# A change to a kernel

A Trainium2 kernel in raw Bass. Each change is traced through the code before it is run; then its result is given, and at the end why.

## The inputs

From the reference program:

~~~python
kernel_name = 'mk_flamingo_gated_d1_seqx_r4_ca9f71'
~~~

The reference program's inputs, by name, type and shape:

~~~text
x: float32 [4, 512, 256]
ctx_512: float32 [4, 1601, 128]
g_xattn: float32 [1]
g_ffn: float32 [1]
L0_xattn_Wk: float32 [256, 256]
L0_xattn_bk: float32 [256]
L0_xattn_Wq: float32 [256, 256]
L0_xattn_bq: float32 [256]
L0_xattn_Wv: float32 [256, 256]
L0_xattn_bv: float32 [256]
L0_xattn_Wck: float32 [128, 256]
L0_xattn_bck: float32 [256]
L0_xattn_Wcq: float32 [256, 256]
L0_xattn_bcq: float32 [256]
L0_xattn_Wcv: float32 [128, 256]
L0_xattn_bcv: float32 [256]
L0_xattn_Wp: float32 [256, 256]
L0_xattn_bp: float32 [256]
L0_ffn_sg: float32 [704, 256]
L0_ffn_su: float32 [704, 256]
L0_ffn_sd: float32 [256, 704]
L0_ffn_rg: float32 [7, 704, 256]
L0_ffn_ru: float32 [7, 704, 256]
L0_ffn_rd: float32 [7, 256, 704]
L0_ffn_wr: float32 [7, 256]
L0_ffn_rb: float32 [7]
~~~

## The kernel

This version passes the check below. Parts that the changes do not touch are left out, as marked.

~~~python
from contextlib import ExitStack
import numpy as np
import concourse.bass as bass
from concourse import mybir
F32 = mybir.dt.float32
BF16 = mybir.dt.bfloat16
U32 = mybir.dt.uint32
ACT = mybir.ActivationFunctionType
ALU = mybir.AluOpType
AX_X = mybir.AxisListType.X
P = 128
B, T, C = 4, 512, 256
TC, CC = 1601, 128
H, D = 16, 16
NB = 4
NU = B * H
TT = T // P
NT = B * TT
# ... lines 19 to 21 left out
NE, I = 7, 704
# ... lines 23 to 26 left out
IT = len(CUTS)
WE = 4 * I + IT * C
# ... lines 29 to 34 left out
SCALE = float(D) ** -0.5
EPS = 1e-5
LOW = -1e30
KROWS = 6 * D
MROWS = 2
VW = 32
NSEL = D + 1
# ... lines 42 to 44 left out
MAX_PIECES = [("cross", qt, j) for qt in range(TT) for j in range(NCH)] + [("tail",), ("pair",), ("self", 2), ("self", 3)]
NMAX = len(MAX_PIECES)
X, Y = True, False
GROUPS = [[(X, 0, 0), (X, 1, 512)], [(X, 2, 0), (Y, 0, 512)], [(Y, 1, 0), (Y, 3, 384), (Y, 2, 512)],
          [(X, 3, 0), (X, 4, 512)], [(X, 5, 0), (X, 6, 512)], [(X, 7, 0), (X, 8, 512)],
          [(X, 9, 0), (X, 10, 512)], [(X, 11, 0), (X, 12, 512)]]
BUFFER = [0, 1, 2, 3, 4, 1, 5, 3]
BUF_AT = [0, 1024, 2048, 2816, 3840, 4864]
# ... lines 53 to 59 left out
WHERE = {(c, kt): BUF_AT[BUFFER[g]] + c0 for g, grp in enumerate(GROUPS) for c, kt, c0 in grp}
NR = 3
# ... lines 62 to 75 left out
def run_steps(eng, step):
    step(0, 0, False, True, True)
    with eng.Fori(0, NU // NR - 1) as i:
        for r in range(NR):
            step(i * NR + (r + 1), (r + 1) % NR, True, True, True)
    for u in range(NR * (NU // NR - 1) + 1, NU):
        step(u, u % NR, True, u + 1 < NU, u + 2 < NU)
PREP_CHUNKS = [(0, 401), (401, 801), (801, 1201), (1201, 1601)]
def width(cross, kt):
    return T if cross else T - kt * P
PE_ORDER = schedule()
def program(nc, a):
    ctx = ExitStack()
    with ctx:
        def sb(name, shape, dt=F32):
            return ctx.enter_context(nc.sbuf_tensor(name, shape, dt))
        def sem(name):
            return ctx.enter_context(nc.semaphore(name))
        q_parts = nc.dram_tensor("q_parts", (NU, D, 3, 2 * T), BF16, kind="Internal").ap()
        k_parts = nc.dram_tensor("k_parts", (NU, D, 3, T + TC), BF16, kind="Internal").ap()
        xn_rows = nc.dram_tensor("xn_rows", (NTOK, C), F32, kind="Internal").ap()
        y_rows = nc.dram_tensor("y_rows", (TOP * NTOK + P, C), F32, kind="Internal").ap()
        ps = ctx.enter_context(nc.psum_tensor("ps", [P, 7, 512], F32))
        ps7 = ctx.enter_context(nc.psum_tensor("ps7", [P, 512], F32))
        x = sb("x", [P, NT, C])
# ... lines 101 to 108 stand in the diff
        for part, n in parts:
            place[part] = (end, end + n)
            end += n
        arena = sb("arena", [P, max(end, (NE + 1) * WE)])
        def region(part):
            return arena[:, place[part][0]:place[part][1]]
# ... lines 115 to 121 stand in the diff
        ident = sb("ident", [P, P])
        masks = region("qst")[:, 0:4 * P]
        sel = sb("sel", [P, 2 * NSEL])
        wq = region("wq").rearrange("p (w k c) -> p w k c", w=3, k=2)
        wck = region("wck")
        wv = region("wv").rearrange("p (k c) -> p k c", k=2)
        wcv = region("wcv")
        wp = sb("wp", [P, 2, C])
        bqk = sb("bqk", [P, 4, 2])
        bv = sb("bv", [P, 3, C])
        gates = sb("gates", [P, 2])
        tg = sb("tg", [P, 2])
        wr = sb("wr", [P, 2, NE])
        rb = sb("rb", [P, E8])
        desc = sb("desc", [P, E8])
        st = sb("st", [P, NT, 6])
# ... lines 138 to 140 left out
        work = sb("work", [P, 3 * 1024])
        cut = work[:, :].bitcast(BF16).rearrange("p (b i t) -> p b i t", b=NB, i=3)
        res = region("res").rearrange("p (b t) -> p b t", b=NB)
        qst = region("qst").bitcast(BF16).rearrange("p (r i t) -> p r i t", r=NR, i=2)
        kst = region("kst").bitcast(BF16).rearrange("p (r t) -> p r t", r=NR)
        vst = region("vst").rearrange("p (r t w) -> p r t w", r=NR, t=VT)
        pr = big[:, 0:BUF_END]
        mx = sb("mx", [P, TT, NCH + 1])
        mneg = sb("mneg", [P, 2, TT])
        mparts = sb("mparts", [P, 2, TT, MROWS], BF16)
        osb = work[:, 2 * T:3 * T]
        rsum = sb("rsum", [P, TT, 2])
        yb = sb("yb", [P, 1, TT, 2, D])
# ... lines 154 to 165 left out
        rt_end = [(NE - 1) * WE]
        def rt(*shape):
# ... lines 168 to 170 left out
            assert rt_end[0] <= NE * WE
# ... lines 172 to 178 left out
        before, ones, slot_of, bounds, below, tile_no, tile_begin, result_row, spare_row = [
            rconst[:, c0:c1] for c0, c1 in ROUTE_AT]
# ... lines 181 to 185 left out
        reached = rt(NSLOT, NE - 1)
# ... lines 187 to 199 left out
        weights = arena[:, 0:(NE + 1) * WE].rearrange("p (e w) -> p e w", e=NE + 1)
        wgs, wus = [weights[:, SHARED, 2 * I * j:2 * I * (j + 1)].rearrange("p (k i) -> p k i", k=2) for j in range(2)]
        wds = weights[:, SHARED, 4 * I:WE].rearrange("p (i c) -> p i c", i=IT)
        sg = shared[:, 0:2 * T].rearrange("p (b t) -> p b t", b=2)
        hT = [work[:, :].rearrange("p (i t) -> p i t", i=IT),
              shared[:, 2 * T:2 * T + IT * T].rearrange("p (i t) -> p i t", i=IT)]
        xg = wp
        yt = bv
        xgT = work[:, 0:4 * P].rearrange("p (b k t) -> p b k t", b=2, k=2)
        gate_s = work[:, 4 * P:4 * P + I].rearrange("p (c i) -> p c i", c=2)
        hid = work[:, 4 * P + I:4 * P + 2 * I].rearrange("p (c i) -> p c i", c=2)
        hidT = work[:, 4 * P + 2 * I:4 * P + 2 * I + IT * P].rearrange("p (i t) -> p i t", i=IT)
# ... lines 212 to 219 stand in the diff
        S = {n: sem(n) for n in names}
        scr = [S[f"scr{i}"] for i in range(NB)]
        stack = [S[f"stack{i}"] for i in range(NR)]
        gathered = [S["gathered0"], S["gathered1"]]
        back_in = [S[f"back{b}"] for b in range(B)]
        block = ctx.enter_context(nc.Block())
        early_loads = [
            (wck, a["Wck"]), (wcv, a["Wcv"]), (bqk[:, :, :], a["bqk"]), (bv[:, :, :], a["bvp"]),
            (ctxT[:, 0:TC], a["ctxT"][:, 0:TC]),
        ]
        EARLY = 16 * len(early_loads)
        weight_loads = [
            (ident[:, :], a["ident"]), (masks, a["masks"]), (sel[:, :], a["sel"]), (desc[:, :], a["desc"]),
# ... lines 233 to 237 left out
            (gates[:, :], a["gates"]),
            (wr[:, :, :], a["wrT"].rearrange("(k p) e -> p k e", p=P)), (rb[:, :], a["rb"]),
            (ctxT[:, TC:B * TC], a["ctxT"][:, TC:B * TC]),
        ]
        LOADED = 16 * len(weight_loads)
        pieces = []
        for b in range(B):
            context = [("split", b, 3, hf, c0, c1) for hf in range(2) for c0, c1 in PREP_CHUNKS]
            context += [("value", b, t) for t in range(TT, VT)]
            tokens = [("turn", b, k) for k in range(2)]
            tokens += [("split", b, t, hf, 0, T) for t in range(3) for hf in range(2)]
            tokens += [("value", b, t) for t in range(TT)]
            pieces += context + tokens
        split_of = {}
        for n, p in enumerate(pieces):
# ... lines 253 to 258 stand in the diff
            u0 = b * H + hf * (H // 2)
            return dst[u0:u0 + H // 2, :, :, at + c0:at + c1].rearrange("u d i c -> (u d) i c")
        def place_of(t):
            return (0, 1, 2) if t < 2 else (2, 1, 0)
        @block.sync
        def _(sp):
            sp.dma_start(x[:, :, :], a["x"].rearrange("(t p) c -> p t c", p=P)).then_inc(S["x_loaded"], 16)
            for dst, src in early_loads:
# ... lines 267 to 281 stand in the diff
                    sp.dma_start(qst[d0:d1, r, :, :].rearrange("p i t -> p (i t)"),
# ... lines 283 to 291 stand in the diff
                    stack_loads(i * NR + (NR + r), r)
            sp.wait_ge(S["qk_done"], (NU - NR) * NG)
            stack_loads(NU - 1, (NU - 1) % NR)
# ... lines 295 to 306 stand in the diff
                sp.dma_start(xn_rows[b * T:(b + 1) * T].rearrange("(t p) c -> p t c", p=P),
                             xn[:, b * TT:(b + 1) * TT, :]).then_inc(S["rows_out"], 16)
            sp.wait_ge(S["routed"], 1)
            sp.dma_start(weights[:, NE - 1, :], a["experts"][NE - 1]).then_inc(S["routed_load"], 16)
            sp.wait_ge(S["scattered"], 16 * NSLOT)
            for b in range(B):
                for k in range(TOP):
                    r0 = k * NTOK + b * T
                    sp.dma_start(results[k][:, b * TT:(b + 1) * TT, :],
                                 y_rows[r0:r0 + T].rearrange("(t p) c -> p t c", p=P)).then_inc(back_in[b], 16)
            for b in range(B):
                sp.wait_ge(S["x2_ready"], NT + TT * (b + 1))
                sp.dma_start(a["out"].rearrange("(t p) c -> p t c", p=P)[:, b * TT:(b + 1) * TT, :],
                             x[:, b * TT:(b + 1) * TT, :]).then_inc(S["stored"], 16)
            sp.wait_ge(S["stored"], 16 * B)
        @block.tensor
        def _(pe):
            def layer_turn(bank, b, k):
                for t in range(TT):
                    mm = pe.transpose(bank[:, t * P:(t + 1) * P], xn[:, b * TT + t, k * P:(k + 1) * P], ident[:, :])
                return mm
            pe.wait_ge(S["early"], EARLY)
            for n, p in enumerate(pieces):
                bk = ps[:, n % 7, :]
# ... lines 331 to 333 left out
                if p[0] == "turn":
                    if p[2] == 0:
                        pe.wait_ge(S["loaded"], LOADED)
                        pe.wait_ge(S["ln_done"], TT * (b + 1))
                    mm = layer_turn(bk, b, p[2])
                elif p[0] == "split":
                    _, _, t, hf, c0, c1 = p
                    if t < 3:
                        pe.wait_ge(S["prep_freed"], turn_end[b])
                        for k in range(2):
                            mm = pe.matmul(bk, wq[:, t, k, hf * P:(hf + 1) * P], xnT[:, k, b * T:(b + 1) * T],
                                           start=(k == 0), stop=(k == 1))
                    else:
                        mm = pe.matmul(bk[:, 0:c1 - c0], wck[:, hf * P:(hf + 1) * P],
                                       ctxT[:, b * TC + c0:b * TC + c1], start=True, stop=True)
                else:
                    t = p[2]
                    if t < TT:
                        for k in range(2):
                            mm = pe.matmul(bk[:, 0:C], xnT[:, k, b * T + t * P:b * T + (t + 1) * P], wv[:, k, :],
                                           start=(k == 0), stop=(k == 1))
                    else:
                        k0 = (t - TT) * P
                        kn = min(P, TC - k0)
                        mm = pe.matmul(bk[0:kn, 0:C], ctxT[:, b * TC + k0:b * TC + k0 + kn], wcv[:, :],
                                       start=True, stop=True)
                mm.then_inc(S["prep_mm"], 1)
            def max_piece(v, r, c):
                out = ps[:, 4 + c % 2, :]
# ... lines 363 to 367 left out
                if kind == "cross":
                    _, qt, j = MAX_PIECES[c]
                    mm = pe.matmul(out, qx[:, qt * P:(qt + 1) * P],
                                   kst[0:KROWS, r, T + j * CHUNK:T + (j + 1) * CHUNK], start=True, stop=True)
                elif kind == "tail":
                    for qt in range(TT):
# ... lines 374 to 386 left out
            def score(u, r, g, i):
                cross, kt, c0 = GROUPS[g][i]
                bk = ps[:, 2 * (g % 2) + c0 // 512, :]
# ... lines 390 to 400 left out
            def values(u, r, i):
                batch, half = divmod(i, 2)
                pe.wait_ge(S["exp_done"], u * NG + (AFTER[batch] + 1))
                for cross, kt in BATCHES[batch]:
# ... lines 405 to 410 left out
                    for q, b0, b1 in tiles:
                        if b0 >= b1:
                            continue
                        c0 = WHERE[cross, kt] + b0 - first
                        mm = pe.matmul(ps[32 * q:32 * q + VW, 6, b0:b1], vst[0:kn, r, TT + kt if cross else kt, :],
                                       pr[0:kn, c0:c0 + b1 - b0],
# ... lines 417 to 419 left out
            def max_rows(v):
                pe.wait_ge(S["m_split"], v + 1)
                for i in range(2):
                    for t in range(TT):
# ... lines 424 to 426 left out
                mm.then_inc(S["rows_tr"], 1)
            def step(u, r, prev, nxt, nxt2):
                for item in PE_ORDER:
                    if item[0] == "score":
                        g = item[1]
                        if item[2] == 0:
                            if g == 0:
                                pe.wait_ge(S["rows_ready"], u * 2 + 2)
# ... lines 435 to 437 left out
                    elif item[0] == "values":
                        if item[1] < 0 and prev:
                            values(u - 1, (r - 1) % NR, NPV + item[1])
                        elif item[1] >= 0:
                            if item[1] == 0:
                                pe.wait_ge(S["v_ready"], u + 1)
                                if prev:
                                    pe.wait_ge(S["o_evac"], u)
# ... lines 446 to 448 left out
                    elif item[0] == "rows" and nxt:
                        if prev:
                            pe.wait_ge(S["y_parts"], u)
                        max_rows(u + 1)
                    elif item[0] == "max":
                        c = item[1]
                        if c < HALF and nxt:
                            max_piece(u + 1, (r + 1) % NR, c + HALF)
                        elif c >= HALF and nxt2:
                            if c == HALF:
                                r2 = (r + 2) % NR
                                pe.wait_ge(stack[r2], (u + 2 - r2) * 32 + 96)
                            max_piece(u + 2, (r + 2) % NR, c - HALF)
            def norm(u):
                for t in range(TT):
                    mm = pe.matmul(ps7[:, t * 2 * NSEL:(t + 1) * 2 * NSEL], osb[:, t * P:(t + 1) * P], sel[:, :],
                                   start=True, stop=True)
                mm.then_inc(S["norm_mm"], 1)
            pe.wait_ge(S["prep_freed"], len(pieces))
            pe.wait_ge(S["pool_chain"], 6)
# ... lines 469 to 471 left out
                max_piece(0, 0, c)
            pe.wait_ge(stack[1], 96)
            for c in range(HALF):
                max_piece(1, 1, c)
            max_rows(0)
            run_steps(pe, step)
            for i in range(3):
                values(NU - 1, (NU - 1) % NR, NPV - 3 + i)
# ... lines 480 to 507 stand in the diff
                                   start=(k == 0), stop=(k == 1))
            mm.then_inc(S["logits_mm"], 1)
            def shared_up(tb):
                for it, (i0, m) in enumerate(CUTS):
                    k0 = tb * IT + it
                    if k0 >= 2:
                        pe.wait_ge(S["h_done"], k0 - 1)
                    for j, w in enumerate((wgs, wus)):
                        for k in range(2):
                            mm = pe.matmul(ps[0:m, 2 * (k0 % 2) + j, :], w[:, k, i0:i0 + m],
                                           xnT[:, k, tb * T:(tb + 1) * T], start=(k == 0), stop=(k == 1))
                    mm.then_inc(S["up_mm"], 1)
            def shared_down(tb):
# ... lines 521 to 523 left out
                for t in range(TT):
                    out = ps[:, 4 + t // 2, (t % 2) * C:(t % 2 + 1) * C]
                    for it, (i0, m) in enumerate(CUTS):
# ... lines 527 to 529 left out
            def count_tokens():
                pe.wait_ge(S["took_ready"], 1)
                flat = took.rearrange("p t e -> p (t e)")
                out = ps[:, 6, :]
# ... lines 534 to 548 left out
            def turn_rows(i, b, bank=5):
                pe.wait_ge(gathered[b], (i - b) * 8 + 16)
                for k in range(2):
                    mm = pe.transpose(ps[:, bank, k * P:(k + 1) * P], xg[:, b, k * P:(k + 1) * P], ident[:, :])
                mm.then_inc(S["turned"], 1)
            def up(i, b, e):
                pe.wait_ge(S["xT_ready"], i + 1)
                for c in range(2):
                    for j in range(2):
                        for k in range(2):
                            o = (2 * j + k) * I + c * CH
                            mm = pe.matmul(ps[:, 2 * c + j, 0:CH], xgT[:, b, k, :], weights[:, bass.ds(e, 1), o:o + CH],
                                           start=(k == 0), stop=(k == 1))
                    mm.then_inc(S["up2_mm"], 1)
            def down(i, e):
# ... lines 564 to 566 left out
                for it, (i0, m) in enumerate(CUTS):
                    o = 4 * I + it * C
                    mm = pe.matmul(ps[:, 4, 0:C], hidT[0:m, it, :], weights[0:m, bass.ds(e, 1), o:o + C],
                                   start=(it == 0), stop=(it == IT - 1))
                mm.then_inc(S["down2_mm"], 1)
            def turn_hidden(i):
                for c in range(2):
                    pe.wait_ge(S["h2_done"], i * 2 + (c + 1))
                    bank = ps[:, 6, :] if c == 0 else ps7
                    for n, (i0, m) in enumerate(CUTS[3 * c:3 * c + 3]):
                        mm = pe.transpose(bank[0:m, n * P:(n + 1) * P], hid[:, c, i0 - c * CH:i0 - c * CH + m], ident[:, :])
                    mm.then_inc(S["h_turned"], 1)
            def expert_of(i):
                return pe.value_load(tile_expert[0:1, bass.ds(i, 1)], min_val=0, max_val=NE - 1)
# ... lines 581 to 600 left out
            pe.wait_ge(S["routed_load"], 16 * NE)
            up(0, 0, expert_of(0))
            pe.wait_ge(S["acc_done"], B)
# ... lines 604 to 611 left out
        def _(act):
            act.wait_ge(S["std_ready"], 1)
            act.activation(sd[:, :], sd[:, :], ACT.Sqrt).then_inc(S["sqrt_done"], 1)
            def first_part(n):
                _, b, t, hf, c0, c1 = pieces[n]
                s = split_of[n]
                act.wait_ge(S["prep_mm"], n + 1)
                if s >= NB:
                    act.wait_ge(scr[s % NB], 16 * (s // NB))
                act.activation(cut[:, s % NB, place_of(t)[0], 0:c1 - c0], ps[:, n % 7, 0:c1 - c0], ACT.Identity,
                               bias=bqk[:, t, hf:hf + 1]).then_inc(S["hi_done"], 1)
            def second_part(n):
                _, b, t, hf, c0, c1 = pieces[n]
                s = split_of[n]
# ... lines 626 to 631 stand in the diff
            for n, n_next in zip(splits, splits[1:]):
                first_part(n_next)
                second_part(n)
            second_part(splits[-1])
            def rows(v, r):
                act.wait_ge(S["rows_tr"], v + 1)
                for i in range(2):
                    p0 = 64 + 32 * i
                    act.activation(qst[KROWS:KROWS + MROWS, r, i, :], ps7[p0:p0 + MROWS, :], ACT.Copy
                                   ).then_inc(S["rows_ready"], 1)
            def sums_out(u):
                act.wait_ge(S["pv_done"], u * NPV)
                act.activation(osb[:, :], ps[:, 6, :], ACT.Copy).then_inc(S["o_evac"], 1)
            def step(u, r, prev, nxt, nxt2):
                for g in range(NG):
                    act.wait_ge(S["qk_done"], u * NG + (g + 1))
                    if prev or FREED[g] > 0:
                        act.wait_ge(S["pv_done"], u * NPV + FREED[g])
                    n = sum(width(c, kt) for c, kt, _ in GROUPS[g])
                    c0 = BUF_AT[BUFFER[g]]
                    act.activation(pr[:, c0:c0 + n],
                                   ps[:, 2 * (g % 2):2 * (g % 2) + 2, :].rearrange("p b n -> p (b n)")[:, 0:n],
                                   ACT.Exp, scale=SCALE).then_inc(S["exp_done"], 1)
                    if g == 2 and prev:
                        sums_out(u)
                    if g == 6 and nxt:
                        rows(u + 1, (r + 1) % NR)
# ... lines 659 to 667 stand in the diff
                for it, (i0, m) in enumerate(CUTS):
                    k0 = tb * IT + it
                    act.wait_ge(S["up_mm"], k0 + 1)
                    if k0 >= 2:
                        act.wait_ge(S["h_done"], k0 - 1)
                    else:
                        act.wait_ge(S["rows_out"], 16 * B)
                    act.activation(sg[0:m, k0 % 2, :], ps[0:m, 2 * (k0 % 2), :], ACT.Silu).then_inc(S["silu_done"], 1)
            shared_silu(0)
            act.wait_ge(S["counts_mm"], 1)
            act.activation(counts.rearrange("p t e -> p (t e)"), ps[:, 6, 0:(NT + 1) * E8], ACT.Copy).then_inc(S["counts_out"], 1)
# ... lines 679 to 681 left out
            act.activation(table, ps7[:, 0:NSLOT], ACT.Copy).then_inc(S["table_out"], 1)
            shared_silu(3)
            def turn(i):
                for c in range(2):
                    act.wait_ge(S["up2_mm"], i * 2 + (c + 1))
                    act.activation(gate_s[:, c, :], ps[:, 2 * c, 0:CH], ACT.Silu).then_inc(S["silu2_done"], 1)
                for c in range(2):
                    act.wait_ge(S["h_turned"], i * 2 + (c + 1))
                    bank = ps[:, 6, :] if c == 0 else ps7
                    m = CUTS[2][1]
                    act.activation(hidT[:, 3 * c:3 * c + 2, :].rearrange("p i t -> p (i t)"), bank[:, 0:2 * P], ACT.Copy)
                    act.activation(hidT[0:m, 3 * c + 2, :], bank[0:m, 2 * P:3 * P], ACT.Copy).then_inc(S["hT_ready"], 1)
# ... lines 694 to 697 left out
        def _(pool):
            pool.memset(v_all[:, :, VT - 1, :], 0.0).then_inc(S["pool_chain"], 1)
            pool.wait_ge(S["pool_chain"], 1)
            pool.memset(vst[:, :, :, D + 1:VW], 0.0).then_inc(S["pool_chain"], 1)
            pool.wait_ge(S["pool_chain"], 2)
            pool.memset(vst[:, :, :, D:D + 1], 1.0).then_inc(S["pool_chain"], 1)
            pool.wait_ge(S["pool_chain"], 3)
            pool.memset(kst[0:KROWS, :, T + TC:T + CPAD], 0.0).then_inc(S["pool_chain"], 1)
            pool.wait_ge(S["pool_chain"], 4)
            pool.memset(kst[KROWS:KROWS + MROWS, :, 0:T + TC], 1.0).then_inc(S["pool_chain"], 1)
            pool.wait_ge(S["pool_chain"], 5)
            pool.memset(kst[KROWS:KROWS + MROWS, :, T + TC:T + CPAD], 0.0).then_inc(S["pool_chain"], 1)
            pool.wait_ge(S["pool_chain"], 6)
            for n, p in enumerate(pieces):
                if p[0] != "split":
                    continue
                _, b, t, hf, c0, c1 = p
                s = split_of[n]
                w = c1 - c0
                if s:
                    pool.wait_ge(S["split_done"], s)
                pool.wait_ge(S["mid_done"], s + 1)
                pool.tensor_tensor(cut[:, s % NB, place_of(t)[2], 0:w], res[:, s % NB, 0:w],
                                   cut[:, s % NB, place_of(t)[1], 0:w], ALU.subtract).then_inc(S["split_done"], 1)
            def value_copy(v, r):
# ... lines 723 to 731 stand in the diff
                        pool.wait_ge(S["pv_done"], u * NPV)
                    value_copy(u + 1, (r + 1) % NR)
                    pool.wait_ge(S["v_ready"], u + 2)
                if prev:
                    head_output(u)
                    pool.wait_ge(S["y_done"], u)
# ... lines 738 to 743 stand in the diff
                if i >= 2:
                    pool.wait_ge(S["turned"], i - 1)
                pool.indirect_dma_start(out=xg[:, i % 2, :], out_offset=None, in_=xn_rows,
                                        in_offset=bass.IndirectOffsetOnAxis(slot_table[:, i, 0:1], 0)
                                        ).then_inc(gathered[i % 2], 16)
            def scatter(i):
                if i:
                    pool.wait_ge(S["scattered"], i * 16)
                pool.wait_ge(S["y_ready"], i + 1)
                pool.indirect_dma_start(out=y_rows, out_offset=bass.IndirectOffsetOnAxis(slot_table[:, i, 1:2], 0),
                                        in_=yt[:, i % 2, :], in_offset=None).then_inc(S["scattered"], 16)
            pool.wait_ge(S["rows_out"], 16 * B)
# ... lines 756 to 758 left out
            for i in range(NSLOT):
                if i + 2 < NSLOT:
                    gather(i + 2)
                scatter(i)
        @block.vector
        def _(dve):
            chain = [0]
            def link(ins):
# ... lines 767 to 776 stand in the diff
                dve.tensor_scalar(sd[:, :], mv[:, :, 1], EPS, None, ALU.add).then_inc(S["std_ready"], 1)
                dve.wait_ge(S["sqrt_done"], k)
                link(dve.reciprocal(rs[:, :], sd[:, :]))
                for t in range(NT):
# ... lines 781 to 793 stand in the diff
                dve.wait_ge(S["prep_mm"], n + 1)
                if p[0] == "turn":
                    dve.tensor_copy(xnT[:, p[2], b * T:(b + 1) * T], bk).then_inc(S["prep_freed"], 1)
                elif p[0] == "split":
                    _, _, t, hf, c0, c1 = p
                    s = split_of[n]
                    dve.wait_ge(S["hi_done"], s + 1)
                    if s >= NB:
                        dve.wait_ge(S["split_done"], s - NB + 1)
                    dve.scalar_tensor_tensor(out=res[:, s % NB, 0:c1 - c0], in0=bk[:, 0:c1 - c0],
                                             scalar=bqk[:, t, hf:hf + 1], in1=cut[:, s % NB, place_of(t)[0], 0:c1 - c0],
                                             op0=ALU.add, op1=ALU.subtract).then_inc(S["prep_freed"], 1)
                else:
                    t = p[2]
                    kn = CTAIL if t == VT - 1 else P
                    dve.tensor_tensor(v_all[0:kn, b * H:(b + 1) * H, t, :],
                                      bk[0:kn, 0:C].rearrange("p (h d) -> p h d", h=H),
                                      bv[0:kn, 0 if t < TT else 1, :].rearrange("p (h d) -> p h d", h=H),
                                      ALU.add).then_inc(S["prep_freed"], 1)
            def reduce_piece(v, c):
                out = ps[:, 4 + c % 2, :]
                piece = MAX_PIECES[c]
                dve.wait_ge(S["max_mm"], v * NMAX + (c + 1))
                if c == 0 and not (isinstance(v, int) and v == 0):
                    dve.wait_ge(S["m_all"], v)
                if piece[0] == "pair" and not (isinstance(v, int) and v == 0):
                    dve.wait_ge(S["m_split"], v)
                if piece[0] == "cross":
                    m = mx[:, piece[1], piece[2]:piece[2] + 1]
                elif piece[0] == "tail":
                    m, out = mx[:, :, NCH], out[:, 0:TT * TAIL].rearrange("p (q k) -> p q k", q=TT)
# ... lines 825 to 829 left out
            def max_parts(v, i):
                if i == 0:
                    dve.wait_ge(S["max_red"], v * NMAX + NMAX)
                    dve.tensor_reduce(mneg[:, 1, :], mx[:, :, :], AX_X, ALU.max).then_inc(S["m_all"], 1)
                if i == 1:
                    dve.wait_ge(S["m_all"], v + 1)
                    dve.tensor_scalar(mparts[:, :, :, 0], mneg[:, :, :], -1.0, None, ALU.mult).then_inc(S["m_hi"], 1)
                if i == 2:
                    dve.wait_ge(S["m_hi"], v + 1)
                    dve.scalar_tensor_tensor(out=mparts[:, :, :, 1], in0=mneg[:, :, :], scalar=-1.0,
                                             in1=mparts[:, :, :, 0], op0=ALU.mult, op1=ALU.subtract
                                             ).then_inc(S["m_split"], 1)
            def outputs(u, i):
                nm = ps7[:, 0:TT * 2 * NSEL].rearrange("p (t s d) -> p t s d", t=TT, s=2)
                if i == 0:
                    dve.wait_ge(S["norm_mm"], u)
                    dve.reciprocal(rsum[:, :, :], nm[:, :, :, D]).then_inc(S["rsum_ready"], 1)
                if i == 1:
                    dve.wait_ge(S["rsum_ready"], u)
                    if not (isinstance(u, int) and u == 1):
                        dve.wait_ge(S["y_done"], u - 1)
                    dve.tensor_tensor(yb[:, 0, :, :, :], nm[:, :, :, 0:D],
                                      rsum[:, :, :].unsqueeze(3).to_broadcast([P, TT, 2, D]), ALU.mult
                                      ).then_inc(S["y_parts"], 1)
# ... lines 854 to 862 left out
                        outputs(u, c - OUTPUTS_AT)
            dve.wait_ge(S["prep_freed"], len(pieces))
            for c in range(NMAX):
                reduce_piece(0, c)
            for i in range(3):
                max_parts(0, i)
            for c in range(HALF):
                reduce_piece(1, c)
# ... lines 871 to 900 stand in the diff
                                   rb[:, 0:NE].unsqueeze(1).to_broadcast([P, NT, NE]), ALU.add))
            def first_largest(src, m, s):
                full = [P, NT, E8]
                link(dve.tensor_reduce(m[:, :], src[:, :, :], AX_X, ALU.max))
                link(dve.tensor_tensor(s[:, :, :], src[:, :, :], m[:, :].unsqueeze(2).to_broadcast(full), ALU.is_equal))
                link(dve.tensor_tensor(key[:, :, :], s[:, :, :], desc[:, :].unsqueeze(1).to_broadcast(full), ALU.mult))
                link(dve.tensor_reduce(km[:, :], key[:, :, :], AX_X, ALU.max))
                link(dve.tensor_tensor(s[:, :, :], key[:, :, :], km[:, :].unsqueeze(2).to_broadcast(full), ALU.is_equal))
            first_largest(lg, m1, s1)
            link(dve.scalar_tensor_tensor(out=lg[:, :, :], in0=s1[:, :, :], scalar=-3e38, in1=lg[:, :, :],
                                          op0=ALU.mult, op1=ALU.add))
            first_largest(lg, m2, s2)
            dve.tensor_tensor(took, s1, s2, ALU.add).then_inc(S["took_ready"], 1)
            dve.tensor_tensor(e2[:, :], m2[:, :], m1[:, :], ALU.subtract).then_inc(S["gap_ready"], 1)
            dve.wait_ge(S["exp2_done"], 1)
            link(dve.tensor_scalar(rd[:, :], e2[:, :], 1.0, None, ALU.add))
            link(dve.reciprocal(rd[:, :], rd[:, :]))
            link(dve.tensor_scalar(weight[:, 0, :], rd[:, :], tg[:, 1:2], None, ALU.mult))
            link(dve.tensor_tensor(weight[:, 1, :], weight[:, 0, :], e2[:, :], ALU.mult))
            def shared_hidden(tb):
                if tb == 1:
                    dve.wait_ge(S["rows_out"], 16 * B)
                if tb >= 2:
                    dve.wait_ge(S["down_mm"], tb - 1)
                for it, (i0, m) in enumerate(CUTS):
                    k0 = tb * IT + it
                    dve.wait_ge(S["silu_done"], k0 + 1)
                    dve.tensor_tensor(hT[tb % 2][0:m, it, :], sg[0:m, k0 % 2, :], ps[0:m, 2 * (k0 % 2) + 1, :],
                                      ALU.mult).then_inc(S["h_done"], 1)
            def shared_out(tb):
                dve.wait_ge(S["down_mm"], tb + 1)
                for t in range(TT):
                    n = tb * TT + t
                    ins = dve.scalar_tensor_tensor(out=x[:, n, :], in0=ps[:, 4 + t // 2, (t % 2) * C:(t % 2 + 1) * C],
                                                   scalar=tg[:, 1:2], in1=x[:, n, :], op0=ALU.mult, op1=ALU.add)
                ins.then_inc(S["acc_done"], 1)
            def first_slots():
# ... lines 938 to 940 left out
                link(dve.tensor_tensor(passed, counts[:, NT, :].unsqueeze(2).to_broadcast(full),
                                       bounds.unsqueeze(1).to_broadcast(full), ALU.is_gt))
                link(dve.tensor_reduce(ntiles, passed, AX_X, ALU.add))
                link(dve.tensor_tensor(earlier, ntiles.unsqueeze(1).to_broadcast([P, E8, E8]),
                                       below.rearrange("p (a b) -> p a b", a=E8), ALU.mult))
                link(dve.tensor_reduce(start, earlier, AX_X, ALU.add))
                full = [P, NSLOT, NE - 1]
                link(dve.tensor_tensor(reached, tile_no.unsqueeze(2).to_broadcast(full),
                                       start[:, 1:NE].unsqueeze(1).to_broadcast(full), ALU.is_ge))
                link(dve.tensor_reduce(expert_no, reached, AX_X, ALU.add))
                link(dve.tensor_copy(tile_expert[:, :], expert_no))
                link(dve.tensor_scalar(start, start, float(P), None, ALU.mult))
                link(dve.tensor_tensor(at, counts[:, 0:NT, :], start.unsqueeze(1).to_broadcast([P, NT, E8]), ALU.add))
                for k, s in enumerate((s1, s2)):
                    link(dve.tensor_tensor(taken, s, at, ALU.mult))
                    link(dve.tensor_reduce(slot[:, k, :], taken, AX_X, ALU.add))
            def table_parts(k):
                full = [P, NT, NSLOT + 1]
                link(dve.tensor_tensor(from_tile, slot[:, k, :].unsqueeze(2).to_broadcast(full),
                                       tile_begin.unsqueeze(1).to_broadcast(full), ALU.is_ge))
                link(dve.tensor_reduce(slot_tile[:, k, :], from_tile[:, :, 1:NSLOT + 1], AX_X, ALU.add))
                link(dve.scalar_tensor_tensor(out=lane[:, k, :], in0=slot_tile[:, k, :], scalar=-float(P), in1=slot[:, k, :],
                                              op0=ALU.mult, op1=ALU.add))
                if k:
                    dve.wait_ge(S["table_mm"], 4)
                link(dve.tensor_tensor(row_in, from_tile[:, :, 0:NSLOT], from_tile[:, :, 1:NSLOT + 1], ALU.subtract))
# ... lines 967 to 985 left out
            def rows_turned(i, b, bank=5):
                dve.wait_ge(S["turned"], i + 1)
                dve.tensor_copy(xgT[:, b, :, :].rearrange("p k t -> p (k t)"), ps[:, bank, 0:2 * P]).then_inc(S["xT_ready"], 1)
            def hidden(i):
                for c in range(2):
                    dve.wait_ge(S["silu2_done"], i * 2 + (c + 1))
                    dve.tensor_tensor(hid[:, c, :], gate_s[:, c, :], ps[:, 2 * c + 1, 0:CH], ALU.mult).then_inc(S["h2_done"], 1)
            def result(i, b, first):
# ... lines 994 to 996 left out
                dve.tensor_copy(yt[:, b, :], ps[:, 4, 0:C]).then_inc(S["y_ready"], 1)
# ... lines 998 to 1024 left out
            dve.wait_ge(S["acc_done"], B)
            for b in range(B):
                dve.wait_ge(back_in[b], 32)
                for k in range(TOP):
                    for t in range(b * TT, (b + 1) * TT):
                        if k:
                            dve.wait_ge(S["first_in"], t + 1)
                        dve.scalar_tensor_tensor(out=x[:, t, :], in0=results[k][:, t, :], scalar=weight[:, k, t:t + 1],
                                                 in1=x[:, t, :], op0=ALU.mult, op1=ALU.add
                                                 ).then_inc(S["x2_ready" if k else "first_in"], 1)
def kernel(**inputs):
# ... lines 1036 to 1055 left out
    experts = [expert_weights(i["rg"][e], i["ru"][e], i["rd"][e]) for e in range(NE)]
# ... lines 1057 to 1081 left out
~~~

## The check

Each version is built for the chip and then run in the instruction-level simulator with its race detector on. The run must end, and the outputs must be finite and agree with the reference within bounds. A version can fail by a data race, a semaphore race, a deadlock, NaN or inf, wrong values, a read of memory that it has not written, or a refusal by the build. The simulator fills memory that was never written with NaN and refuses most reads of bytes that still belong to an earlier tile. The race detector takes semaphore waits and drains, with what follows from them, as order. Queue order serves between TensorE's matmuls and transposes, except in the row-tile case below; on another engine it does not order a compute instruction's write after an earlier compute instruction's read, whatever the distance. It also counts as data races, when nothing orders them, two engines on one PSUM bank and 32-partition quadrant, reads included; two matmuls from different row tiles of one tiling mode into one bank and quadrant; and two Pool instructions in which different Q7 cores both read or both write the same 16 partitions, the cores being counted from each operand's start partition. A wait on an engine's compute instruction covers its earlier compute instructions. Most reads of SBUF or PSUM bytes last written under another tensor's name are refused, padding included.

## Change 1, to the kernel above

~~~diff
--- before.py
+++ after.py
@@ -101,8 +101,6 @@
         xnT = sb("xnT", [P, 2, B * T])
         shared = sb("shared", [P, NT * C])
         xn = shared[:, :].rearrange("p (t c) -> p t c", t=NT)
-        y = shared[:, :].rearrange("p (u t d) -> p u t d", u=NU, t=TT)
-        acc = xn
         parts = [("values", NU * VT * D), ("big", B * TC), ("kst", NR * (T + CPAD) // 2), ("qst", NR * T),
                  ("vst", NR * VT * VW), ("wq", 6 * C), ("wck", C), ("wv", 2 * C), ("wcv", C), ("res", NB * 512)]
         place, end = {}, 0
@@ -115,7 +113,6 @@
         v_all = region("values").rearrange("p (u t d) -> p u t d", u=NU, t=VT)
         big = region("big")
         ctxT = big
-        ytok = big[:, 0:NT * C].rearrange("p (t c) -> p t c", t=NT)
         identb = sb("identb", [P, P], BF16)
         maskq = sb("maskq", [P, 3 * P], BF16)
         maskk = sb("maskk", [P, P], BF16)
@@ -212,8 +209,8 @@
         results = [xnT[:, :, :].rearrange("p k (t c) -> p (k t) c", c=C), xn]
         names = ("loaded early x_loaded setup_done ln_done std_ready sqrt_done prep_mm prep_freed hi_done mid_done "
                  "split_done scr0 scr1 scr2 scr3 stack0 stack1 stack2 v_ready qk_done exp_done pv_done max_mm max_red "
-                 "m_all m_hi m_split rows_tr rows_ready o_evac norm_mm rsum_ready y_parts y_done y_tokens dve_chain "
-                 "pool_chain tail_mm tail_freed x2_ready tanh_done logits_mm gap_ready exp2_done "
+                 "m_all m_hi m_split rows_tr rows_ready o_evac norm_mm rsum_ready y_parts y_done  dve_chain "
+                 "pool_chain tail_mm tail_freed x2_ready tanh_done bias_gated x_biased logits_mm gap_ready exp2_done "
                  "rows_out took_ready counts_mm counts_out lane_ready table_mm table_out "
                  "shared_load routed_load route_load up_mm silu_done h_done down_mm acc_done gathered0 gathered1 turned xT_ready "
                  "up2_mm silu2_done h2_done h_turned hT_ready down2_mm y_ready scattered back0 back1 back2 back3 first_in stored routed").split()
@@ -253,6 +250,7 @@
             if p[0] == "split":
                 split_of[n] = len(split_of)
         NSPLIT = len(split_of)
+        FIRST = NSPLIT // B
         turn_end = {b: 1 + max(n for n, p in enumerate(pieces) if p[:2] == ("turn", b)) for b in range(B)}
         def scratch(b, t, hf, c0, c1):
             dst, at = ((q_parts, 0), (q_parts, T), (k_parts, 0), (k_parts, T))[t]
@@ -267,15 +265,6 @@
                 sp.dma_start(dst, src).then_inc(S["early"], 16)
             for dst, src in weight_loads:
                 sp.dma_start(dst, src).then_inc(S["loaded"], 16)
-            for n, p in enumerate(pieces):
-                if p[0] != "split":
-                    continue
-                _, b, t, hf, c0, c1 = p
-                s = split_of[n]
-                sp.wait_ge(S["split_done"], s + 1)
-                sp.dma_start(scratch(b, t, hf, c0, c1), cut[:, s % NB, :, 0:c1 - c0]).then_inc(scr[s % NB], 16)
-            for i in range(NB):
-                sp.wait_ge(scr[i], 16 * len(range(i, NSPLIT, NB)))
             def stack_loads(u, r):
                 for d0, d1 in ((0, 48), (48, 80), (80, 96)):
                     n = (d1 - d0) // D
@@ -283,9 +272,21 @@
                                  q_parts[bass.ds(u, 1), :, 0:n, :].rearrange("a d i t -> (a i) d t")).then_inc(stack[r], 16)
                     sp.dma_start(kst[d0:d1, r, 0:T + TC],
                                  k_parts[bass.ds(u, 1), :, 3 - n:3, :].rearrange("a d i t -> (a i) d t")).then_inc(stack[r], 16)
-            sp.wait_ge(S["pool_chain"], 6)
-            for r in range(NR):
-                stack_loads(r, r)
+            for n, p in enumerate(pieces):
+                if p[0] != "split":
+                    continue
+                _, b, t, hf, c0, c1 = p
+                s = split_of[n]
+                if s == FIRST + NB:
+                    for i in range(NB):
+                        sp.wait_ge(scr[i], 16 * len(range(i, FIRST, NB)))
+                    sp.wait_ge(S["pool_chain"], 6)
+                    for r in range(NR):
+                        stack_loads(r, r)
+                sp.wait_ge(S["split_done"], s + 1)
+                sp.dma_start(scratch(b, t, hf, c0, c1), cut[:, s % NB, :, 0:c1 - c0]).then_inc(scr[s % NB], 16)
+            for i in range(NB):
+                sp.wait_ge(scr[i], 16 * len(range(i, NSPLIT, NB)))
             with sp.Fori(0, NU // NR - 1) as i:
                 for r in range(NR):
                     sp.wait_ge(S["qk_done"], i * (NR * NG) + NG * (r + 1))
@@ -295,12 +296,7 @@
             sp.wait_ge(S["pv_done"], NU * NPV)
             sp.dma_start(weights[:, SHARED, :], a["experts"][SHARED]).then_inc(S["shared_load"], 16)
             sp.dma_start(rconst, a["route"]).then_inc(S["route_load"], 16)
-            held = [e for e in range(NE) if e * WE < place["big"][0] + NT * C and (e + 1) * WE > place["big"][0]]
             for e in range(NE - 1):
-                if e not in held:
-                    sp.dma_start(weights[:, e, :], a["experts"][e]).then_inc(S["routed_load"], 16)
-            sp.wait_ge(S["tail_mm"], 8)
-            for e in held:
                 sp.dma_start(weights[:, e, :], a["experts"][e]).then_inc(S["routed_load"], 16)
             for b in range(B):
                 sp.wait_ge(S["ln_done"], NT + TT * (b + 1))
@@ -480,28 +476,29 @@
             pe.wait_ge(S["o_evac"], NU)
             pe.wait_ge(S["y_parts"], NU - 1)
             norm(NU)
-            pe.wait_ge(S["y_tokens"], B)
+            pe.wait_ge(S["y_done"], NU)
             for n in range(8):
                 b, k = divmod(n, 2)
-                bk = ps[:, n % 4, :]
                 if n >= 4:
                     pe.wait_ge(S["tail_freed"], n - 3)
-                for t in range(TT):
-                    mm = pe.transpose(bk[:, t * P:(t + 1) * P], ytok[:, b * TT + t, k * P:(k + 1) * P], ident[:, :])
-                mm.then_inc(S["tail_mm"], 1)
+                layer_turn(ps[:, n % 4, :], b, k).then_inc(S["tail_mm"], 1)
             for t in range(NT):
-                bk = ps[:, 4 + t % 2, 0:C]
-                pe.wait_ge(S["tail_freed"], 8 if t < 2 else 8 + t - 1)
+                bk = ps[:, 4 + t % 3, 0:C]
+                if t % TT == 0:
+                    pe.wait_ge(S["tail_freed"], 2 * (t // TT) + 2)
+                if t >= 3:
+                    pe.wait_ge(S["x2_ready"], t - 2)
                 for k in range(2):
                     mm = pe.matmul(bk, xnT[:, k, t * P:(t + 1) * P], wp[:, k, :], start=(k == 0), stop=(k == 1))
                 mm.then_inc(S["tail_mm"], 1)
-            pe.wait_ge(S["ln_done"], 2 * NT)
             for n in range(8):
                 b, k = divmod(n, 2)
+                if k == 0:
+                    pe.wait_ge(S["ln_done"], NT + TT * (b + 1))
                 if n >= 4:
-                    pe.wait_ge(S["tail_freed"], 8 + NT + n - 3)
+                    pe.wait_ge(S["tail_freed"], 8 + n - 3)
                 layer_turn(ps[:, n % 4, :], b, k).then_inc(S["tail_mm"], 1)
-            pe.wait_ge(S["tail_freed"], 16 + NT)
+            pe.wait_ge(S["tail_freed"], 16)
             for t in range(NT):
                 for k in range(2):
                     mm = pe.matmul(ps7[:, t * E8:t * E8 + NE], xnT[:, k, t * P:(t + 1) * P], wr[:, k, :],
@@ -626,6 +623,8 @@
                 act.wait_ge(S["prep_freed"], n + 1)
                 act.activation(cut[:, s % NB, place_of(t)[1], 0:c1 - c0], res[:, s % NB, 0:c1 - c0], ACT.Copy
                                ).then_inc(S["mid_done"], 1)
+            act.wait_ge(S["loaded"], LOADED)
+            act.activation(tg[:, :], gates[:, :], ACT.Tanh).then_inc(S["tanh_done"], 1)
             act.wait_ge(S["early"], EARLY)
             splits = sorted(split_of)
             first_part(splits[0])
@@ -659,9 +658,16 @@
             rows(0, 0)
             run_steps(act, step)
             sums_out(NU)
-            act.activation(tg[:, :], gates[:, :], ACT.Tanh).then_inc(S["tanh_done"], 1)
+            for n in range(8):
+                b, k = divmod(n, 2)
+                act.wait_ge(S["tail_mm"], n + 1)
+                act.activation(xnT[:, k, b * T:(b + 1) * T], ps[:, n % 4, :], ACT.Copy).then_inc(S["tail_freed"], 1)
             act.wait_ge(S["std_ready"], 2)
             act.activation(sd[:, :], sd[:, :], ACT.Sqrt).then_inc(S["sqrt_done"], 1)
+            for n in range(8):
+                b, k = divmod(n, 2)
+                act.wait_ge(S["tail_mm"], 9 + NT + n)
+                act.activation(xnT[:, k, b * T:(b + 1) * T], ps[:, n % 4, :], ACT.Copy).then_inc(S["tail_freed"], 1)
             act.wait_ge(S["gap_ready"], 1)
             act.activation(e2[:, :], e2[:, :], ACT.Exp).then_inc(S["exp2_done"], 1)
             def shared_silu(tb):
@@ -723,9 +729,10 @@
                 src = v_all[:, bass.ds(v, 1), :, :]
                 pool.tensor_copy(vst[:, r:r + 1, :, 0:D], src).then_inc(S["v_ready"], 1)
             def head_output(u):
-                dst = y[:, bass.ds(u - 1, 1), :, :]
+                v = u - 1
+                dst = xn[:, bass.ds(v // H * TT, TT), bass.ds(v % H * D, D)]
                 pool.wait_ge(S["y_parts"], u)
-                pool.tensor_tensor(dst, yb[:, 0:1, :, 0, :], yb[:, 0:1, :, 1, :], ALU.add).then_inc(S["y_done"], 1)
+                pool.tensor_tensor(dst, yb[:, 0, :, 0, :], yb[:, 0, :, 1, :], ALU.add).then_inc(S["y_done"], 1)
             def step(u, r, prev, nxt, nxt2):
                 if nxt:
                     if prev:
@@ -738,6 +745,10 @@
             pool.wait_ge(S["prep_freed"], len(pieces))
             value_copy(0, 0)
             pool.wait_ge(S["v_ready"], 1)
+            pool.wait_ge(S["bias_gated"], 1)
+            for t in range(NT):
+                pool.tensor_tensor(x[:, t, :], x[:, t, :], bv[:, 2, :], ALU.add).then_inc(S["x_biased"], 1)
+                pool.wait_ge(S["x_biased"], t + 1)
             run_steps(pool, step)
             head_output(NU)
             def gather(i):
@@ -767,10 +778,7 @@
                 chain[0] += 1
                 ins.then_inc(S["dve_chain"], 1)
                 dve.wait_ge(S["dve_chain"], chain[0])
-            def layernorm(k):
-                for t in range(NT - 1):
-                    dve.bn_stats(st[:, t, :], x[:, t, :])
-                link(dve.bn_stats(st[:, NT - 1, :], x[:, NT - 1, :]))
+            def normalise(k):
                 for t in range(NT - 1):
                     dve.bn_aggr(mv[:, t, :], st[:, t, :])
                 link(dve.bn_aggr(mv[:, NT - 1, :], st[:, NT - 1, :]))
@@ -781,13 +789,18 @@
                     dve.tensor_scalar(xn[:, t, :], x[:, t, :], mv[:, t, 0:1], rs[:, t:t + 1],
                                       ALU.subtract, ALU.mult).then_inc(S["ln_done"], 1)
             dve.wait_ge(S["x_loaded"], 16)
-            layernorm(1)
+            for t in range(NT - 1):
+                dve.bn_stats(st[:, t, :], x[:, t, :])
+            link(dve.bn_stats(st[:, NT - 1, :], x[:, NT - 1, :]))
+            normalise(1)
             dve.wait_ge(S["early"], EARLY)
             dve.wait_ge(S["loaded"], LOADED)
             dve.tensor_copy(maskq[:, :], masks[:, 0:3 * P])
             dve.tensor_copy(maskk[:, :], masks[:, 3 * P:4 * P])
             dve.tensor_copy(identb[:, :], ident[:, :]).then_inc(S["setup_done"], 1)
             dve.wait_ge(S["pool_chain"], 1)
+            dve.wait_ge(S["tanh_done"], 1)
+            dve.tensor_scalar(bv[:, 2, :], bv[:, 2, :], tg[:, 0:1], None, ALU.mult).then_inc(S["bias_gated"], 1)
             for n, p in enumerate(pieces):
                 bk = ps[:, n % 7, :]
                 b = p[1]
@@ -871,30 +884,17 @@
             run_steps(dve, step)
             for i in range(2):
                 outputs(NU, i)
-            dve.wait_ge(S["tanh_done"], 1)
-            dve.wait_ge(S["y_done"], NU)
-            for b in range(B):
-                dve.tensor_copy(ytok[:, b * TT:(b + 1) * TT, :].rearrange("p t (h d) -> p t h d", h=H),
-                                y[:, b * H:(b + 1) * H, :, :].rearrange("p h t d -> p t h d")).then_inc(S["y_tokens"], 1)
-            for n in range(8):
-                b, k = divmod(n, 2)
-                dve.wait_ge(S["tail_mm"], n + 1)
-                dve.tensor_copy(xnT[:, k, b * T:(b + 1) * T], ps[:, n % 4, :]).then_inc(S["tail_freed"], 1)
+            dve.wait_ge(S["x_biased"], NT)
             for t in range(NT):
                 dve.wait_ge(S["tail_mm"], 9 + t)
-                row = osb[:, (t % 2) * C:(t % 2 + 1) * C]
-                if t >= 2:
-                    dve.wait_ge(S["x2_ready"], t - 1)
-                dve.tensor_tensor(row, ps[:, 4 + t % 2, 0:C], bv[:, 2, :], ALU.add).then_inc(S["tail_freed"], 1)
-                dve.wait_ge(S["tail_freed"], 9 + t)
-                dve.scalar_tensor_tensor(out=x[:, t, :], in0=row, scalar=tg[:, 0:1], in1=x[:, t, :],
+                dve.scalar_tensor_tensor(out=x[:, t, :], in0=ps[:, 4 + t % 3, 0:C], scalar=tg[:, 0:1], in1=x[:, t, :],
                                          op0=ALU.mult, op1=ALU.add).then_inc(S["x2_ready"], 1)
+                if t:
+                    dve.wait_ge(S["x2_ready"], t)
+                    dve.bn_stats(st[:, t - 1, :], x[:, t - 1, :])
             dve.wait_ge(S["x2_ready"], NT)
-            layernorm(2)
-            for n in range(8):
-                b, k = divmod(n, 2)
-                dve.wait_ge(S["tail_mm"], 9 + NT + n)
-                dve.tensor_copy(xnT[:, k, b * T:(b + 1) * T], ps[:, n % 4, :]).then_inc(S["tail_freed"], 1)
+            link(dve.bn_stats(st[:, NT - 1, :], x[:, NT - 1, :]))
+            normalise(2)
             link(dve.memset(lg[:, :, NE:E8], -3e38))
             dve.wait_ge(S["logits_mm"], 1)
             link(dve.tensor_tensor(lg[:, :, 0:NE], ps7[:, 0:NT * E8].rearrange("p (t e) -> p t e", t=NT)[:, :, 0:NE],
~~~

### Trace

1. The hunks in order.
 - Aliases `y`, `acc` and `ytok` go.
 - `y_tokens` goes from the names; `bias_gated` and `x_biased` come.
 - `FIRST = NSPLIT // B` is new.
 - SP: the first three `stack_loads` move inside the split loop, at `s == FIRST + NB`. The `held` split goes, so experts 0..5 load right after `pv_done`.
 - PE tail: waits `y_done`, transposes `xn` into banks 0-3, projects into banks 4-6, waits `x2_ready` and per-batch `ln_done`; `tail_freed` now ends at 16.
 - ACT: Tanh moves early; sixteen copies into `xnT` replace DVE's.
 - Pool: `head_output` writes `xn` through two dynamic slices; the gated bias is added to `x`.
 - DVE: `normalise` is split from the statistics, `bv[:, 2, :]` is scaled, the tail loop is fused.

2. Split numbering. Each batch has 8 context splits and 6 token splits, so 14; NSPLIT is 56 and FIRST is 14. The early loads run at s = 18, after DMAs 0..17 are issued. The waits use `range(i, 14, 4)`: counts 4, 4, 3, 3, so 64, 64, 48, 48.

3. Could DMA 16's partial increments meet the scr0 wait of 64 before DMA 12 lands? The Trainium skill (DMA page, why the increment is 16) warns that two in-flight DMAs sharing a semaphore do this. DMA 16 follows `split_done` 17, which needs `hi_done` for s = 16, and `first_part` there runs `act.wait_ge(scr[s % NB], 16 * (s // NB))`, that is 64. So 0, 4, 8 and 12 had landed before 16 was issued. Likewise s = 17 needs scr1 at 64, s = 14 needs scr2 at 48, s = 15 needs scr3 at 48. The offset NB is what makes these waits exact.

4. What do the early loads read? Units 0, 1 and 2, all batch 0, written by splits 0..13. Batch 1 writes start at unit 16, so DMAs 14.. touch other DRAM. In `k_parts`, columns 0:T come from t = 2 and T:T+TC from t = 3; both are in batch 0's splits.

5. What do the early loads overwrite? `masks` lies in `region("qst")`, read by DVE into `maskq` and `maskk`. SP has waited for `split_done` 18, which follows `mid_done`, which follows ACT's `prep_freed` wait, incremented by DVE after those copies. The pool memsets of `kst` are closed by `pool_chain` 6, and they come first on Pool, so no cycle. Each stack receives 6 x 16 = 96, as PE's `stack[1]` wait expects.

6. Early Tanh. ACT waits `loaded`, whose DMAs SP issues before any split, and `gates` is among them. ACT's Sqrt precedes it, so DVE's `normalise(1)` is not held. DVE then waits `tanh_done` and scales `bv[:, 2, :]`; `bv` arrived with `early`, which DVE waited. PE's early pieces wait on DVE only as before. No circular wait appears.

7. Pool's bias add writes `x[:, t, :]`. Could DVE still be reading `x` for the first norm? Pool waits `bias_gated`, incremented after `normalise(1)` in DVE's order, and a wait covers earlier instructions. That also orders the x load and the `bv` scaling. DVE reads `x` next only after `x_biased` NT. The arithmetic is x + g*b, then + g*proj, equal to the old g*(proj + b) + x apart from rounding.

8. `head_output`: v = u - 1, `dst = xn[:, bass.ds(v // H * TT, TT), bass.ds(v % H * D, D)]`.
 - v = 0: tiles 0:4, columns 0:16.
 - v = 37: 37//16 = 2, tiles 8:12; 37 % 16 = 5, columns 80:96.
 - v = 63: tiles 12:16, columns 240:256.
 Shape [P, 4, 16] matches `yb[:, 0, :, 0, :]`. This is the token layout that `layer_turn` reads. Inside the loop v is an expression; whether the builder lowers `//` and `%` is not shown, though H is a power of two. Both operands are in SBUF, which Pool may use. The prep transposes of `xn` ended before `prep_freed` len(pieces), which Pool waited.

9. PE tail, first eight transposes. `y_done` NU orders every head write. Banks 0-3 were last read by Exp; PE's `values` waits on `exp_done` cover that. At n = 4, `tail_freed` 1 frees bank 0; at n = 7, 4 frees bank 3. ACT's copy n waits `tail_mm` n+1, and `xnT`'s old PE readers lie earlier on PE.

10. Projection. Is bank 6 free at t = 2? It held the value sums; PE waits `o_evac` NU first. Banks 4 and 5 were last read by DVE reductions: `y_done` NU follows Pool's wait on `y_parts` NU, a later DVE instruction. At t = 0, 4, 8, 12 the waits are `tail_freed` 2, 4, 6, 8, both copies of the batch. At t = 3, bank 4 was used by t = 0, and `x2_ready` 1 means it was read; at t = 15, bank 4 was t = 12's and 13 is awaited. Bank x quadrant conflicts close here.

11. DVE loop. t waits `tail_mm` 9+t, correct after eight transposes. `x2_ready` t means rows 0..t-1 are written, so `bn_stats` of row t-1 is ordered. At the end, row 15 follows `x2_ready` 16 and is linked, which covers statistics 0..14 before `bn_aggr`. One tensor input comes from PSUM, the other from SBUF, which the Trainium skill (PSUM page) allows.

12. Second norm. DVE overwrites `xn` after `tail_mm` 24, beyond PE's y transposes. PE waits `ln_done` 20, 24, 28, 32. Banks 0-3 are free by `tail_freed` 8, waited at t = 12; n = 4..7 wait 9..12. ACT's copies wait `tail_mm` 25..32, which is 9 + 16 + n, past the projection's reads of `xnT`. ACT needs `std_ready` 2 between its two groups, and DVE reaches that without needing the second group. The final wait of 16 matches sixteen copies. DVE's reads of banks 4-6 precede `ln_done` 32, so the later users of those banks are ordered.

13. Expert loads after `pv_done`. The old delay protected `ytok` in `big`; it no longer exists. `pr` in `big` was read by the PV matmuls counted in that wait, and `stack` and `vst` data by earlier PE work. `routed_load` still totals 6 + 1 loads, 16 * NE. Loads 0..5 go to separate slices.

14. Removed names. No printed line still uses `y`, `acc`, `ytok` or `y_tokens`. DVE's removed `tanh_done` wait now stands earlier, ahead of every use of `tg`. The removed `y_done` wait on DVE guarded the `ytok` copies; DVE's overwrite of `xn` is now ordered through PE.

15. Weighing. No fault was met. The riskiest new access is the early reload of `qst`/`kst` with its partial scratch waits; `act.wait_ge(scr[s % NB], 16 * (s // NB))` closes it. What remains is the lowering of the divided index and unprinted lines. The forecast is that the version passes.

Verdict before the run: it passes the check (chance of passing: 87 in 100).

### Result

The version failed with a data race.

~~~text
RaceCondition: Single-core race (core 0)
WRITE(work) without proper synchronization with prior op READ(work) that updates scr1 to 224, but this WRITE only waited on scr1 >= 208. The prior op is SDMA packets on HWDGE queue of SP (qSPDynamicHW) engines 0,1,2,3,4,5,6,7,8,9,10,11,12,13,14,15 (#90 on engine 0).
Prior Instruction I-201 :  SP DMACopy wait:S[split_done]>=54 out=[dt.bfloat16@q_parts_set+2753024:[[1024, 384], [1, 1], [1, 512]]] in=[dt.bfloat16@work_set+1536:[[6144, 128], [512, 3], [1, 512]]] queue=qSPDynamicHW mode=Copy oob_is_err=True cce_op=AluOpType.bypass single_packet=False ant_dge_precooked=False  update:S[scr1]+=16
Current Instruction I-3178 : ACT Activation wait:S[pv_done]>=R[Activation_tmp_3156] out=[dt.float32@work_set+1024:[[3072, 128], [1, 512]]] in=[dt.float32@ps_set+3072:[[3584, 128], [1, 512]], 0, 1, 0] func=ActivationFunctionType.Copy  update:S[o_evac]++1
~~~

## Trying a fix

The message pairs split 53's DMA, which waits `split_done` 54, reads `cut` and raises scr1 to 224, with ACT's `sums_out` write of `osb`. Both lie in `work`. ACT's last scr1 wait is in `first_part` for s = 53: 16 * (53 // 4) = 208. Formerly SP waited for all scratch DMAs before `stack_loads(0, 0)`, so PE's stack waits, and ACT through them, covered them. The change issues units 0 to 2 at s = 18; only unit 3's load follows SP's final waits, and the `osb` write of unit 0's sums, in step 1, can precede it. The DMAs of splits 52, 54 and 55 have the same gap. ACT must wait 224 on all four scr semaphores before its first `osb` write. Doing so after `second_part(splits[-1])` keeps the early loads and puts no wait in the unit loop.

~~~diff
--- before.py
+++ after.py
@@ -633,4 +633,6 @@
                 second_part(n)
             second_part(splits[-1])
+            for i in range(NB):
+                act.wait_ge(scr[i], 16 * len(range(i, NSPLIT, NB)))
             def rows(v, r):
                 act.wait_ge(S["rows_tr"], v + 1)
~~~

Each scr semaphore ends at 14 * 16 = 224, so the waits cover every read of `cut` before any `osb` write. Later users of `work` follow through `o_evac`. SP's remaining DMAs need only `split_done`, and Pool needs the `mid_done` increments that ACT has already issued, so no cycle arises. No increment follows the awaited counts. The remaining risk is a second race hidden behind this one, perhaps in the rewritten tail; none was found there, so a pass is likely. Chance of passing: 87 in 100.

The patched version passed the check.

The run confirms that the four waits end the race, and no second fault showed; the patched version was not run on a chip. The patch supplies the missing order, with more than the fault needs. "ACT must wait 224 on all four scr semaphores" is false: `osb` touches slot 1 alone, so scr1 suffices. The patch also gives up overlap of `rows(0, 0)` and unit 0's Exp with the last stores; `sums_out` could hold the scr1 wait (not run).

## Why change 1 failed

An engine may rewrite bytes that a DMA reads only once it knows that DMA complete, as by a wait for its full completion count; the DMA page of the Trainium skill says only the full count shows that a DMA is done. `osb = work[:, 2 * T:3 * T]` covers bf16 columns 2048 to 3072 of `work`, and slot 1 of `cut` covers 1536 to 3072, so `osb` lies on its planes 1 and 2. Slots 0, 2 and 3 share no bytes with it, so "The DMAs of splits 52, 54 and 55 have the same gap" holds for the missing waits but not for a race. "only unit 3's load follows SP's final waits" is also too narrow: the loads of units 3 to 63 all do. Whether the first `osb` write can come before unit 3's load depends on `schedule()`, which is left out; the message shows that no wait orders that write after split 53's DMA.

Before the change, SP's final `scr` loop stood ahead of all `stack_loads`, and PE's `stack` waits, then `pv_done`, carried that order to ACT. A chip has no such order either once the loads move. An overtaken read would store head sums in `q_parts`. The attention work of unit 0 and the first groups of unit 1 likely hide it in time (not run).

The trace in hindsight. Step 5 asked what the early loads overwrite and looked only at `qst` and `kst`. No step listed what the moved loads had ordered for ACT. The printed lines `cut = work[:, :].bitcast(BF16)...` and `osb = work[:, 2 * T:3 * T]` show the shared bytes, and `first_part` shows ACT's last wait, one store short on each slot. Step 3 counted the partial waits correctly, but only for batch 0's stores. Its sentence "The offset NB is what makes these waits exact" is false: at `s == FIRST` only DMAs 0 to 13 would have been issued, and the same counts would be exact. With the offset, it is ACT's `scr` waits in `first_part` that keep the increments of DMAs 14 to 17 from filling the counts early. Step 15 called `act.wait_ge(scr[s % NB], 16 * (s // NB))` the closing line; it closes the early DRAM read and leaves the last store of slot 1 open, which the patched version waits for.

To carry over. When a load is moved ahead of a full completion wait, list every later writer that was ordered only through that load, and check aliases of the buffer the outstanding DMAs still read, here `osb` over slot 1 of `cut`.
